# A change to a kernel

A Trainium2 kernel in raw Bass. Each change is traced through the code before it is run; then its result is given, and at the end why.

## The inputs

From the reference program:

~~~python
kernel_name = 'mk_xattn_seq_d4_seqx_r4_6c9fbd'
~~~

The reference program's inputs, by name, type and shape:

~~~text
x: float32 [16, 128, 512]
ctx_2048: float32 [16, 128, 512]
mask_1x1xSxS2_fc1: float32 [1, 1, 128, 128]
mask_Bx1xSxS2_ff1: float32 [16, 1, 128, 128]
mask_Bx1xSxS2_ff0: float32 [16, 1, 128, 128]
mask_BxS2_ik0: int32 [16, 128]
L0_xattn_ln1_s: float32 [512]
L0_xattn_ln1_b: float32 [512]
L0_xattn_w_qkv: float32 [512, 1536]
L0_xattn_b_qkv: float32 [1536]
L0_xattn_w_ao: float32 [512, 512]
L0_xattn_b_ao: float32 [512]
L0_xattn_ln2_s: float32 [512]
L0_xattn_ln2_b: float32 [512]
L0_xattn_w_q: float32 [512, 512]
L0_xattn_b_q: float32 [512]
L0_xattn_w_kv: float32 [512, 1024]
L0_xattn_b_kv: float32 [1024]
L0_xattn_w_co: float32 [512, 512]
L0_xattn_b_co: float32 [512]
L0_xattn_ln3_s: float32 [512]
L0_xattn_ln3_b: float32 [512]
L0_xattn_w1: float32 [512, 2048]
L0_xattn_b1: float32 [2048]
L0_xattn_w2: float32 [2048, 512]
L0_xattn_b2: float32 [512]
L1_xattn_Wq: float32 [512, 512]
L1_xattn_bq: float32 [512]
L1_xattn_Wk: float32 [512, 128]
L1_xattn_bk: float32 [128]
L1_xattn_Wv: float32 [512, 128]
L1_xattn_bv: float32 [128]
L1_xattn_Wo: float32 [512, 512]
L1_xattn_bo: float32 [512]
L1_xattn_gamma: float32 [512]
L1_xattn_beta: float32 [512]
L2_xattn_ln1_w: float32 [512]
L2_xattn_ln1_b: float32 [512]
L2_xattn_ln2_w: float32 [512]
L2_xattn_ln2_b: float32 [512]
L2_xattn_maa_x: float32 [512]
L2_xattn_maa_w1: float32 [512, 160]
L2_xattn_maa_w2: float32 [5, 32, 512]
L2_xattn_maa_stack: float32 [1, 5, 512]
L2_xattn_time_decay: float32 [512]
L2_xattn_td_w1: float32 [512, 64]
L2_xattn_td_w2: float32 [64, 512]
L2_xattn_u: float32 [32, 16, 1]
L2_xattn_Wr: float32 [512, 512]
L2_xattn_Wk: float32 [512, 512]
L2_xattn_Wv: float32 [512, 512]
L2_xattn_Wg: float32 [512, 512]
L2_xattn_Wo: float32 [512, 512]
L2_xattn_gn_w: float32 [512]
L2_xattn_gn_b: float32 [512]
L2_xattn_ffn_maa_k: float32 [512]
L2_xattn_ffn_maa_r: float32 [512]
L2_xattn_Wfk: float32 [512, 512]
L2_xattn_Wfr: float32 [512, 512]
L2_xattn_Wfv: float32 [512, 512]
L3_xattn_q_w: float32 [512, 512]
L3_xattn_q_b: float32 [512]
L3_xattn_kv_w: float32 [512, 1024]
L3_xattn_kv_b: float32 [1024]
L3_xattn_out_w: float32 [512, 512]
L3_xattn_out_b: float32 [512]
L3_xattn_postnorm_w: float32 [512]
L3_xattn_mlp_w1: float32 [512, 2048]
L3_xattn_mlp_b1: float32 [2048]
L3_xattn_mlp_w2: float32 [2048, 512]
L3_xattn_mlp_b2: float32 [512]
~~~

## The kernel

This version passes the check below. Parts that the changes do not touch are left out, as marked.

~~~python
from contextlib import ExitStack
import numpy as np
import concourse.bass as bass
from concourse import mybir
F32 = mybir.dt.float32
I32 = mybir.dt.int32
ALU = mybir.AluOpType
ACT = mybir.ActivationFunctionType
AX = mybir.AxisListType
B = 16
T = 128
D = 512
C = D // 128
SL = 2
NIT = B // SL
TT = SL * T
# ... lines 17 to 20 left out
NMIX = 5
DD = 64
# ... lines 23 to 35 stand in the diff
        engine.wait_ge(sem, count)
class Ring:
    def __init__(self, name, sem, banks, items):
        assert len(items) % len(banks) == 0
        self.banks, self.items = banks, {item: n for n, item in enumerate(items)}
# ... lines 41 to 45 left out
    def bank(self, item):
        return self.banks[self.index(item)]
    def full_sem(self, item):
        return self.full[self.index(item)]
    def free_sem(self, item):
        return self.free[self.index(item)]
# ... lines 52 to 57 left out
    def uses_with(self, it, item):
        return it * self.per_bank + self.items[item] // len(self.banks) + 1
    def wait_free(self, engine, it, start=None, read=()):
        need = {}
        for item in read:
# ... lines 63 to 65 left out
        for bank, uses in need.items():
# ... lines 67 to 75 left out
        if item in self.ahead:
# ... lines 77 to 82 left out
    def uses_with(self, it, item):
        return self.uses_before(it, item) + 1
# ... lines 85 to 106 left out
def bcast(ap, shape, axis):
    return ap.unsqueeze(axis).to_broadcast(shape)
def sequences(engine, it):
    return [it * SL + k if isinstance(it, int) else engine.snap(it * SL + k) for k in range(SL)]
def row_stats(nc, dve, rows, stats, touched, sems, it, eps, mean_square=False):
# ... lines 112 to 119 left out
    if mean_square:
        nc.vector.tensor_tensor(stats[:, :, 8:9], stats[:, :, 6:7], stats[:, :, 6:7], ALU.mult).then_inc(var_done, 1)
        dve.wait_ge(var_done, it * 2 + 1)
        nc.vector.scalar_tensor_tensor(stats[:, :, 9:10], stats[:, :, 8:9], eps, stats[:, :, 7:8],
                                       ALU.add, ALU.add).then_inc(var_done, 1)
    else:
        nc.vector.tensor_scalar(stats[:, :, 9:10], stats[:, :, 7:8], eps, None, ALU.add).then_inc(var_done, 2)
def rstd_on_pool(nc, pool, stats, rstd, minus_half, var_done, rstd_done, it):
# ... lines 128 to 134 stand in the diff
    NK = 2 * T if latent else T
    KB = NK // 128
    NH = 32 if grouped else 16
    HD = D // NH
    U = 2 * SL if grouped or latent else SL
    UPS = U // SL
    HU = NH // UPS
    DVE_COPIES, ACT_COPIES = (0, 1), (2, 3)
    PARTS = 2
    HP = HU // PARTS
    scale = cfg["scale"]
    Wq, Wk, Wv, Wo = weights
    ident, minus_half = const["ident"], const["minus_half"]
# ... lines 148 to 164 stand in the diff
        def ps(name, shape):
            return stack.enter_context(nc.psum_tensor(f"{kind}_{name}", shape, F32))
        sem = Semaphores(nc, kind, stack)
        x = sb("x", [128, SL, D])
        xres = sb("xres", [128, SL, D])
        xn = sb("xn", [128, SL, D]) if normed else None
# ... lines 171 to 183 stand in the diff
        S = sb("scores", [128, 2, 16, 128])
        negmax = sb("negmax", [128, 2, HU])
        rowsum = sb("rowsum", [128, SL, NH])
# ... lines 187 to 218 stand in the diff
        block = stack.enter_context(nc.Block())
        @block.sync
        def _(sp):
            def load(it, after=None):
# ... lines 223 to 232 left out
                for k in range(SL):
# ... lines 234 to 249 left out
                    else:
                        sp.dma_start(msk[:, k, :], mask[seq[k]]).then_inc(mask_loaded[k], 16)
            def store(it):
                seq = sequences(sp, it)
                for k in range(SL):
                    if grouped:
                        sp.wait_ge(y_done, it * SL + k + 1)
                    else:
# ... lines 258 to 263 stand in the diff
                load(it + 1, after=it)
                store(it)
            store(NIT - 1)
            sp.wait_ge(stored, 16 * B)
        @block.gpsimd
        def _(pool):
            def norm_scale(it):
                rstd_on_pool(nc, pool, stats, rstd, minus_half, norm_sems[2], rstd_done, it)
# ... lines 272 to 280 stand in the diff
                if kind == "self" and isinstance(it, int) and it == 0:
                    const["rows_load"].wait(pool)
                for k in range(SL):
# ... lines 284 to 286 left out
                    elif not isinstance(it, int) or it > 0:
                        pool.wait_ge(pj.free_sem(("out", k)), pj.uses_with(it - 1, ("out", k)))
                    nc.gpsimd.tensor_tensor(xres[:, k, :], x[:, k, :], row(cfg["bo"]), ALU.add)\
                        .then_inc(xres_done, 1)
                if normed:
                    add_bias(it, 0, 0)
                    if not last:
                        norm_scale(it + 1)
                    for part in range(1, PARTS):
# ... lines 296 to 301 stand in the diff
            if grouped:
                norm_scale(NIT - 1)
        @block.scalar
        def _(act):
# ... lines 306 to 310 left out
            def rows_features(it):
                for k in range(SL):
                    act.wait_ge(pj.full_sem(("x", k)), pj.uses_with(it, ("x", k)))
                    nc.scalar.copy(src_t[:, :, k, NK - T:NK],
                                   pj.bank(("x", k))[:, :].rearrange("p (c t) -> p c t", c=C))\
# ... lines 316 to 350 stand in the diff
                    nc.scalar.copy(PT[:, r, :, :], pt.bank((u, r))[:, :].rearrange("p (i t) -> p i t", i=4))\
                        .then_inc(pt.free_sem((u, r)), 1)
            def body(it, last=False):
                for u in range(U - 1):
# ... lines 355 to 362 stand in the diff
                    queries_keys(it + 1, "q")
                if last:
                    copy_probs(it, U - 2)
                exponentials(it, U - 1)
                if not last:
                    queries_keys(it + 1, "k" if normed else "qk")
# ... lines 369 to 377 stand in the diff
            run_iterations(act, body)
        @block.vector
        def _(dve):
# ... lines 381 to 386 stand in the diff
                row_stats(nc, dve, [x[:, k, :] for k in range(SL)], stats, touched, norm_sems, it, cfg["eps"])
            def norm_apply(it):
                dve.wait_ge(rstd_done, it + 1)
                if not isinstance(it, int) or it > 0:
                    dve.wait_ge(pj.full_sem(("x", 1)), pj.uses_with(it - 1, ("x", 1)))
                for k in range(SL):
                    nc.vector.tensor_scalar(xn[:, k, :], x[:, k, :], stats[:, k, 6:7], rstd[:, k, :],
                                            ALU.subtract, ALU.mult).then_inc(xn_done, 1)
            def rows_features(it):
                for k in range(SL):
                    dve.wait_ge(pj.full_sem(("x", k)), pj.uses_with(it, ("x", k)))
                    for c in range(C):
                        last = nc.vector.tensor_scalar(src_t[:, c, k, :], pj.bank(("x", k))[:, c * 128:c * 128 + 128],
# ... lines 400 to 417 stand in the diff
                    dve.wait_ge(y_steps, it * 4 + 2 * k + 1)
                    nc.vector.tensor_tensor(xres[:, k, :], xres[:, k, :], row("g_gamma"), ALU.mult)\
# ... lines 420 to 423 left out
            def body(it, last=False):
                if not grouped:
                    for k in range(SL):
                        dve.wait_ge(mask_loaded[k], it * 16 + 16)
                        if latent:
                            wait_count(dve, scores_read, it * U)
                            nc.vector.tensor_scalar(bias[:, k, 0:T], key_mask[:, k, :], 0.0, -3.0e38,
                                                    ALU.is_equal, ALU.mult).then_inc(bias_done, 1)
                        else:
                            wait_count(dve, bias_added, it * U * PARTS)
                            nc.vector.tensor_scalar(bias[:, k, :], msk[:, k, :], 1.0, 10000.0,
                                                    ALU.subtract, ALU.mult).then_inc(bias_done, 1)
                def values(n):
# ... lines 437 to 446 stand in the diff
                    out, src = S[:, u % 2, :, :], sc[:, :, :].rearrange("p r (i t) -> p (r i) t", i=4)
                    if latent:
                        dve.wait_ge(bias_done, it * 2 + k + 1)
                        out = out.rearrange("p (a kb) t -> p a (kb t)", kb=2)
                        src = sc[:, :, :].rearrange("p r (i t) -> p (r i) t", i=2)
                        nc.vector.scalar_tensor_tensor(out, src, scale, bcast(bias[:, k, :], [128, 8, NK], 1),
                                                       ALU.mult, ALU.add).then_inc(scores_read, 1)
# ... lines 454 to 458 left out
                def row_max(u, parts=range(PARTS)):
                    for part in parts:
                        if normed:
# ... lines 462 to 486 stand in the diff
                        copy_probs(u - 1)
                    scale_and_mask(u)
# ... lines 489 to 502 left out
                    else:
# ... lines 504 to 512 left out
                        if grouped and u == 1 and not first_of_all:
# ... lines 514 to 527 stand in the diff
                    else:
                        nc.vector.tensor_tensor(o[:, k, :], pj.bank(("out", k))[:, :], xres[:, k, :], ALU.add)\
# ... lines 530 to 541 left out
        def _(pe):
# ... lines 543 to 584 left out
            def body(it, last=False):
                def begin(item):
                    wait_count(pe, pj.free_sem(item), pj.uses_before(it, item))
                def project_values():
                    kv = ctx_sb if kind in ("cross", "group") else src_t
                    for n in range(v_items):
                        begin(("v", n))
                        k, kb = n // KB, n % KB
                        for c in range(C):
                            product = nc.tensor.matmul(pj.bank(("v", n))[:, 0:vw], kv[:, c, k, kb * 128:kb * 128 + 128],
                                                    Wv[:, c, :], start=c == 0, stop=c == C - 1)
                        product.then_inc(pj.full_sem(("v", n)), 1)
                def scores(u):
# ... lines 598 to 611 stand in the diff
                                m = i + (4 // KB) * (u % UPS)
                                product = nc.tensor.matmul(sc[:, r, i * NK:(i + 1) * NK],
                                                        q_t[32 * r:32 * r + 32, m, k * T:k * T + T],
                                                        k_t[32 * r:32 * r + 32, m, k * NK:(k + 1) * NK],
                                                        start=True, stop=True)
# ... lines 617 to 626 stand in the diff
                    pe.wait_ge(pt.free_sem((u, r)), pt.uses_with(it, (u, r)))
                    if r == 0:
                        if u % UPS == 0:
                            begin(("pv", k))
                        if u == 0:
# ... lines 632 to 650 stand in the diff
                    own_weights.wait(pe, 3)
                project_values()
                for u in range(U):
# ... lines 654 to 657 left out
                        transpose_probs(u, 1)
# ... lines 659 to 665 stand in the diff
                        project(it + 1)
# ... lines 667 to 683 stand in the diff
                    product.then_inc(pj.full_sem(("out", k)), 1)
# ... lines 685 to 687 left out
def mlp_phase(nc, cfg, const, x_in, x_out, x_res, weights, own_weights, next_weights):
    name, rms = cfg["name"], cfg["rms"]
    W1, W2 = weights
    ident, minus_half, vec, row = const["ident"], const["minus_half"], const["vec"], const["row"]
    with ExitStack() as stack:
        def sb(n, shape):
            return stack.enter_context(nc.sbuf_tensor(f"{name}_{n}", shape, F32))
        sem = Semaphores(nc, name, stack)
# ... lines 696 to 712 left out
        stored = sem("stored")
# ... lines 714 to 781 left out
            def normalise(it):
                for k in range(SL):
                    dve.wait_ge(x_loaded[k], it * 16 + 16)
                row_stats(nc, dve, [x[:, k, :] for k in range(SL)], stats, touched, norm_sems, it, cfg["eps"],
                          mean_square=rms)
                dve.wait_ge(rstd_done, it + 1)
                for k in range(SL):
                    if not isinstance(it, int) or it > 0:
                        dve.wait_ge(px.full_sem(("x", k)), px.uses_with(it - 1, ("x", k)))
                    if rms:
                        nc.vector.tensor_scalar(xn[:, k, :], x[:, k, :], rstd[:, k, :], None, ALU.mult)\
                            .then_inc(xn_done, 1)
                    else:
                        nc.vector.tensor_scalar(xn[:, k, :], x[:, k, :], stats[:, k, 6:7], rstd[:, k, :],
                                                ALU.subtract, ALU.mult).then_inc(xn_done, 1)
# ... lines 797 to 844 left out
def recurrence_phase(nc, const, x_in, x_out, ctx, state_t, weights, own_weights, next_weights):
    W, maa_w1, maa_w2a, maa_w2b, td_w1, td_w2 = weights
    ident, minus_half, vec, row = const["ident"], const["minus_half"], const["vec"], const["row"]
    MIX_AT = {1: 0, 0: 1, 2: 2, 3: 3, 4: 4}
    JH = HS // 2
    UNITS = [(m, jh) for m in range(C) for jh in range(2)]
    NU = len(UNITS)
    with ExitStack() as stack:
        def sb(n, shape, dt=F32):
            return stack.enter_context(nc.sbuf_tensor(f"rec_{n}", shape, dt))
        def ps(n, shape):
            return stack.enter_context(nc.psum_tensor(f"rec_{n}", shape, F32))
        sem = Semaphores(nc, "rec", stack)
# ... lines 858 to 875 left out
        k_t = sb("k_t", [128, SL, C, T])
# ... lines 877 to 882 left out
        A = sb("A", [128, JH, T])
        S = [sb(f"S{i}", [128, JH, T]) for i in range(2)]
# ... lines 885 to 915 left out
        stored = sem("stored")
# ... lines 917 to 1369 left out
            def begin(ring, s, item, read=()):
                ring.wait_free(pe, s.it, (item, s.k), [(other, s.k) for other in read])
            def done(ring, s, item, last):
                last.then_inc(ring.full_sem((item, s.k)), 1)
            def transpose(ring, s, item, src):
                for c in range(C):
                    last = nc.tensor.transpose(ring.bank((item, s.k))[:, c * 128:c * 128 + 128], src(c), ident)
                done(ring, s, item, last)
# ... lines 1378 to 1552 left out
    def __init__(self, sem, name, pairs, late=()):
        self.loads = [(sem(f"weights_{name}{n}"), dst, src, n in late) for n, (dst, src) in enumerate(pairs)]
    def start(self, engine, late=False):
        for loaded, dst, src, is_late in self.loads:
            if is_late == late:
                engine.dma_start(dst, src).then_inc(loaded, 16)
    def wait(self, engine, which=None):
        for loaded, *_ in self.loads if which is None else [self.loads[which]]:
            engine.wait_ge(loaded, 16)
def build(nc, a, out):
    with ExitStack() as stack:
        def sb(name, shape, dt=F32):
            return stack.enter_context(nc.sbuf_tensor(name, shape, dt))
        def sem(name):
            return stack.enter_context(nc.semaphore(name))
        rows_between = [nc.dram_tensor(f"rows_{n}", (B, T, D), F32, kind="Internal").ap() for n in "ABCDEF"]
        offsets, width = {}, 0
# ... lines 1570 to 1572 left out
        vectors = sb("vectors", [128, width])
        rows = sb("rows", [128, len(ROWS), D])
# ... lines 1575 to 1583 stand in the diff
        }
        def view(region, parts):
            at, out = 0, []
# ... lines 1587 to 1596 left out
        A_w = view(region_a, square)
        A_load = WeightLoad(sem, "A", list(zip(A_w, [a[f"A_w{i}"] for i in "qkvo"])), late=range(4))
        C_w, C_load = load("C", region_a, mlp, [a["C_w1"], a["C_w2"]])
# ... lines 1600 to 1602 left out
        E_load = WeightLoad(sem, "E", list(zip(E_w[:10], E_sources)) + [
# ... lines 1604 to 1609 left out
        memset_done = sem("memset_done")
# ... lines 1611 to 1639 stand in the diff
            recurrence_phase(nc, const, rD, rE, a["s0"], a["state_t"],
                             (W, E_w[8], maa_w2a, maa_w2b, E_w[9], td_w2), E_load, F_load)
# ... lines 1642 to 1648 stand in the diff
def layout(i):
    g = {k: np.asarray(v) for k, v in i.items()}
    def w(m):
        return m.reshape(-1, 128, m.shape[1]).transpose(1, 0, 2)
    def cols(v):
        return v.reshape(-1, 128).T
    L0, L1, L2, L3 = (f"L{n}_xattn_" for n in range(4))
    qkv, kv = g[L0 + "w_qkv"], g[L0 + "w_kv"]
    bqkv, bkv = g[L0 + "b_qkv"], g[L0 + "b_kv"]
# ... lines 1658 to 1679 stand in the diff
        "x": g["x"], "ctx_t": ctx.reshape(B, T, C, 128).transpose(0, 3, 2, 1),
        "state_t": ctx[:, 0:2, :].reshape(B, 2, C, 128).transpose(0, 3, 1, 2),
# ... lines 1682 to 1684 left out
        "vectors": np.concatenate([cols(vec[n]) for n, _ in VECTORS], axis=1),
        "rows": np.concatenate([row[n] for n in ROWS]).reshape(1, -1),
# ... lines 1687 to 1701 stand in the diff
    return {k: np.ascontiguousarray(v) for k, v in a.items()}
# ... lines 1703 to 1713 left out
~~~

## The check

Each version is built for the chip and then run in the instruction-level simulator with its race detector on. The run must end, and the outputs must be finite and agree with the reference within bounds. A version can fail by a data race, a semaphore race, a deadlock, NaN or inf, wrong values, a read of memory that it has not written, or a refusal by the build. The simulator fills memory that was never written with NaN and refuses most reads of bytes that still belong to an earlier tile.

## Change 1, to the kernel above

~~~diff
--- before.py
+++ after.py
@@ -23,13 +23,13 @@
 HS = 16
 NHR = D // HS
 HPT = 128 // HS
-VECTORS = [("ln1_s", 4), ("ln1_b", 4), ("b_q0", 4), ("b_k0", 4), ("b_v0", 4),
-           ("ln2_s", 4), ("ln2_b", 4), ("b_q1", 4), ("b_k1", 4), ("b_v1", 4),
+VECTORS = [("ln1_s", 4), ("ln1_b", 4), ("b_q0", 4), ("b_k0", 4),
+           ("ln2_s", 4), ("ln2_b", 4), ("b_q1", 4), ("b_k1", 4),
            ("ln3_s", 4), ("ln3_b", 4), ("b1", 16),
-           ("g_bq", 4), ("g_bk", 1), ("g_bv", 4),
+           ("g_bq", 4), ("g_bk", 1),
            ("r_ln1_w", 4), ("r_ln1_b", 4), ("r_ln2_w", 4), ("r_ln2_b", 4), ("maa_x", 4),
            ("maa_stack", 20), ("time_decay", 4), ("u", 4), ("ffn_k", 4), ("ffn_r", 4),
-           ("p_bq", 4), ("p_bk", 4), ("p_bv", 4), ("p_norm", 4), ("p_b1", 16)]
+           ("p_bq", 4), ("p_bk", 4), ("p_norm", 4), ("p_b1", 16)]
 ROWS = ["b_ao", "b_co", "b2", "g_bo", "g_gamma", "g_beta", "gn_w", "gn_b", "p_bo", "p_b2"]
 def wait_count(engine, sem, count):
     if not isinstance(count, int) or count > 0:
@@ -128,7 +128,7 @@
     pool.wait_ge(var_done, it * 2 + 2)
     nc.gpsimd.tensor_tensor(rstd[:, :, 0:1], stats[:, :, 9:10], minus_half[:, 0:SL].unsqueeze(2), ALU.pow)\
         .then_inc(rstd_done, 1)
-def attention_phase(nc, cfg, const, x_in, x_out, ctx_t, mask, weights, own_weights, next_weights):
+def attention_phase(nc, cfg, const, x_in, x_out, ctx_t, mask, value_bias, weights, own_weights, next_weights):
     kind = cfg["kind"]
     normed = kind in ("self", "cross")
     grouped, latent = kind == "group", kind == "latent"
@@ -148,17 +148,15 @@
     vec, row = const["vec"], const["row"]
     def early_transposes(u):
         return latent or grouped and u > 0
-    def blocks(u):
-        out = []
-        for r in range(4):
-            for i in range(4):
-                if grouped:
-                    out.append(((4 * (r % 2) + i) * 4 + 2 * (u % 2) + r // 2, 0))
-                elif latent:
-                    out.append((4 * (2 * (u % 2) + i // 2) + r, i % 2))
-                else:
-                    out.append((4 * i + r, 0))
-        return out
+    def slots(b):
+        return [4 * r + b for r in range(4)]
+    def head_slots(j):
+        first = 4 * (j % 4) + KB * (j // 4)
+        return slice(first, first + KB)
+    def sum_column(u, j):
+        if grouped:
+            return (2 * (u % 2) + j // 8) * 8 + 2 * (j % 4) + j // 4 % 2
+        return 8 * (u % UPS) + j if latent else j
     with ExitStack() as stack:
         def sb(name, shape, dt=F32):
             return stack.enter_context(nc.sbuf_tensor(f"{kind}_{name}", shape, dt))
@@ -171,13 +169,14 @@
         stats = sb("stats", [128, SL, 10])
         rstd = sb("rstd", [128, SL, 1])
         touched = sb("touched", [128, 1])
+        v_bias = sb("v_bias", [128, D])
         src_t = sb("src_t", [128, C, SL, NK])
         ctx_sb = sb("ctx_t", [128, C, SL, T]) if kind in ("cross", "group") else None
         q_t = sb("q_t", [128, C, TT])
-        k_t = sb("k_t", [128, 1 if grouped else C, SL * NK])
-        k_diag = sb("k_diag", [128, SL, 8, T]) if grouped else None
+        k_t = sb("k_t", [128, C, SL * NK]) if not grouped else None
+        k_pair = sb("k_pair", [128, SL, 2, T]) if grouped else None
         vw = 128 if grouped else D
-        v = sb("v", [128, SL, KB, vw])
+        v = sb("v", [128, SL, KB, 256 if grouped else D])
         msk = sb("mask", [128, SL, NK]) if not latent else None
         bias = sb("bias", [128, SL, NK]) if not grouped else None
         key_mask = sb("key_mask", [128, SL, T], I32) if latent else None
@@ -187,32 +186,37 @@
         rinv = sb("rinv", [128, SL, NH])
         PT = sb("probs_t", [128, 4, 4, 128])
         o = sb("o", [128, SL, D])
+        ri = sb("ri", [128, D])
+        rinv_by_feature = sb("rinv_by_feature", [128, SL, D])
         o_t = sb("o_t", [128, SL, C, T])
         sc = ps("sc", [128, 4, BANK])
         pj_banks = [ps(f"pj{i}", [128, BANK]) for i in range(2)]
         pt_banks = [ps(f"pt{i}", [128, BANK]) for i in range(2)]
         k_items = v_items = 4 if latent else 2
-        early_ot = [("pv", 0), ("ot", 0)] if U == 4 else []
+        early_ot = [("pv", 0), ("ri", 0)] if U == 4 else []
         pj = AheadRing("pj", sem, pj_banks, before=[("v", n) for n in range(v_items)] + early_ot,
                        ahead=[("x", 0), ("x", 1), ("q", 0), ("q", 1)] + [("k", n) for n in range(k_items)],
-                       after=[(w, k) for w in ("pv", "ot", "out") for k in range(SL) if (w, k) not in early_ot])
+                       after=[item for item in [("pv", 0), ("ri", 0), ("pv", 1), ("ri", 1), ("out", 0), ("out", 1)]
+                              if item not in early_ot])
         pt = Ring("pt", sem, pt_banks, [(u, r) for u in range(U) for r in range(4)])
         x_loaded = [sem(f"x_loaded{k}") for k in range(SL)]
         ctx_loaded = [sem(f"ctx_loaded{k}") for k in range(SL)]
         mask_loaded = [sem(f"mask_loaded{k}") for k in range(SL)]
         stored = sem("stored")
+        v_bias_loaded = sem("v_bias_loaded")
         norm_sems = (sem("stat_done"), sem("aggr_done"), sem("var_done"))
         rstd_done = sem("rstd_done")
         xn_done = sem("xn_done")
         xres_done = sem("xres_done")
         bias_done = sem("bias_done")
-        diag_done = sem("diag_done")
+        padded = sem("padded")
         scores_ready = sem("scores_ready")
         scores_read = sem("scores_read")
         bias_added = sem("bias_added")
         max_done = sem("max_done")
         exp_done = sem("exp_done")
         rinv_done = sem("rinv_done")
+        rinv_spread = sem("rinv_spread")
         y_steps = sem("y_steps")
         y_done = sem("y_done")
         stack.callback(sem.clear)
@@ -258,6 +262,7 @@
                         sp.wait_ge(pj.free_sem(("out", k)), pj.uses_with(it, ("out", k)))
                     sp.dma_start(x_out[seq[k]], o[:, k, :]).then_inc(stored, 16)
             load(0)
+            sp.dma_start(v_bias[:, :], value_bias.to_broadcast([128, D])).then_inc(v_bias_loaded, 16)
             load(1, after=0)
             store(0)
             with sp.Fori(1, NIT - 1) as it:
@@ -272,9 +277,15 @@
             def add_bias(it, u, part):
                 pool.wait_ge(bias_done, it * 2 + u + 1)
                 pool.wait_ge(scores_read, it * U + u + 1)
-                at = slice(part * HP, (part + 1) * HP)
-                nc.gpsimd.tensor_tensor(S[:, u, at, :], S[:, u, at, :], bcast(bias[:, u, :], [128, HP, T], 1),
+                half = S[:, u, :, :].rearrange("p (r h) t -> p r h t", r=4)[:, :, 2 * part:2 * part + 2, :]
+                nc.gpsimd.tensor_tensor(half, half,
+                                        bias[:, u, :].unsqueeze(1).unsqueeze(1).to_broadcast([128, 4, 2, T]),
                                         ALU.add).then_inc(bias_added, 1)
+            def spread_inverse(it, k):
+                pool.wait_ge(rinv_done, it * 2 + k + 1)
+                by_head = bcast(rinv[:, k, :], [128, NH, HD], 2)
+                nc.gpsimd.tensor_tensor(rinv_by_feature[:, k, :].rearrange("p (h d) -> p h d", h=NH),
+                                        by_head, bcast(const["ones"][:, 0:NH], [128, NH, HD], 2), ALU.mult).then_inc(rinv_spread, 1)
             def body(it, last=False):
                 if grouped and not (isinstance(it, int) and it == 0):
                     norm_scale(it - 1)
@@ -296,6 +307,8 @@
                         add_bias(it, 0, part)
                     for part in range(PARTS):
                         add_bias(it, 1, part)
+                for k in range(SL):
+                    spread_inverse(it, k)
             if normed:
                 norm_scale(0)
             run_iterations(pool, body)
@@ -316,35 +329,27 @@
                         .then_inc(pj.free_sem(("x", k)), 1)
             def queries_keys(it, part=("q", "k")):
                 for w, n_items, bias_name in (("q", 2, cfg["bq"]), ("k", k_items, cfg["bk"])):
-                    for n in range(n_items if w in part else 0):
+                    for n in range(n_items if w in part and not (w == "k" and grouped) else 0):
                         act.wait_ge(pj.full_sem((w, n)), pj.uses_with(it, (w, n)))
                         bank = pj.bank((w, n))
-                        if w == "k" and grouped:
-                            last = nc.scalar.activation(k_t[:, 0, n * T:(n + 1) * T], bank[:, 0:T],
-                                                        ACT.Identity, bias=vec(bias_name, 0))
-                        else:
-                            per = 1 if w == "k" and latent else 2
-                            width = TT if w == "q" else SL * NK
-                            dst = q_t if w == "q" else k_t
-                            for i in range(per):
-                                last = nc.scalar.activation(dst[:, n * per + i, :], bank[:, i * width:(i + 1) * width],
-                                                            ACT.Identity, bias=vec(bias_name, n * per + i))
+                        per = 1 if w == "k" and latent else 2
+                        width = TT if w == "q" else SL * NK
+                        dst = q_t if w == "q" else k_t
+                        for i in range(per):
+                            last = nc.scalar.activation(dst[:, n * per + i, :], bank[:, i * width:(i + 1) * width],
+                                                        ACT.Identity, bias=vec(bias_name, n * per + i))
                         last.then_inc(pj.free_sem((w, n)), 1)
             def exponentials(it, u):
                 if u % UPS == 0:
                     wait_count(act, rinv_done, it * 2)
-                for j, h in enumerate([h for h, kb in blocks(u) if kb == 0]):
+                for j in range(HU):
                     if j % HP == 0:
                         act.wait_ge(max_done, (it * U + u) * PARTS + j // HP + 1)
-                    nc.scalar.activation(S[:, u % 2, j * KB:(j + 1) * KB, :], S[:, u % 2, j * KB:(j + 1) * KB, :],
-                                         ACT.Exp, bias=negmax[:, u % 2, j:j + 1],
-                                         accum_out=rowsum[:, u // UPS, h:h + 1]).then_inc(exp_done, 1)
-            def output_features(it, k):
-                act.wait_ge(pj.full_sem(("ot", k)), pj.uses_with(it, ("ot", k)))
-                for c in range(C):
-                    last = nc.scalar.activation(o_t[:, k, c, :], pj.bank(("ot", k))[:, c * 128:c * 128 + 128],
-                                                ACT.Identity, bias=vec(cfg["bv"], c))
-                last.then_inc(pj.free_sem(("ot", k)), 1)
+                    at = head_slots(j)
+                    nc.scalar.activation(S[:, u % 2, at, :], S[:, u % 2, at, :],
+                                         ACT.Exp, bias=negmax[:, u % 2, at.start // KB:at.start // KB + 1],
+                                         accum_out=rowsum[:, u // UPS, sum_column(u, j):sum_column(u, j) + 1])\
+                        .then_inc(exp_done, 1)
             def copy_probs(it, u):
                 for r in ACT_COPIES:
                     act.wait_ge(pt.full_sem((u, r)), pt.uses_with(it, (u, r)))
@@ -355,8 +360,6 @@
                     if not normed and u > 0:
                         copy_probs(it, u - 1)
                     exponentials(it, u)
-                if early_ot:
-                    output_features(it, 0)
                 if not normed and not last:
                     rows_features(it + 1)
                 if normed and not last:
@@ -369,9 +372,6 @@
                 if not last:
                     copy_probs(it, U - 2)
                 copy_probs(it, U - 1)
-                if not early_ot:
-                    output_features(it, 0)
-                output_features(it, 1)
             if not normed:
                 rows_features(0)
             queries_keys(0)
@@ -381,6 +381,10 @@
             if latent:
                 nc.vector.memset(bias[:, :, T:NK], 0.0).then_inc(y_steps, 1)
                 dve.wait_ge(y_steps, 1)
+            if grouped:
+                nc.vector.memset(v[:, :, :, :], 0.0).then_inc(padded, 1)
+                dve.wait_ge(padded, 1)
+            dve.wait_ge(v_bias_loaded, 16)
             def norm_stats(it):
                 for k in range(SL):
                     dve.wait_ge(x_loaded[k], it * 16 + 16)
@@ -400,18 +404,21 @@
                                                        vec(cfg["ln_s"], c), vec(cfg["ln_b"], c), ALU.mult, ALU.add)
                     last.then_inc(pj.free_sem(("x", k)), 1)
             def key_blocks(it):
-                for k in range(SL):
-                    dve.wait_ge(pj.free_sem(("k", k)), pj.uses_with(it, ("k", k)))
-                    wait_count(dve, scores_ready, it * U)
-                    nc.vector.tensor_tensor(k_diag[:, k, :, :], bcast(k_t[:, 0, k * T:k * T + T], [128, 8, T], 1),
-                                            bcast(const["head_mask"], [128, 8, T], 2), ALU.mult)\
-                        .then_inc(diag_done, 1)
+                wait_count(dve, scores_ready, it * U)
+                for k in range(SL):
+                    dve.wait_ge(pj.full_sem(("k", k)), pj.uses_with(it, ("k", k)))
+                    for i in range(2):
+                        last = nc.vector.tensor_scalar(k_pair[:, k, i, :], pj.bank(("k", k))[:, 0:T],
+                                                       vec(cfg["bk"], 0), const["parity"][:, i:i + 1],
+                                                       ALU.add, ALU.mult)
+                    last.then_inc(pj.free_sem(("k", k)), 1)
             def output_stats(it):
                 for k in range(SL):
                     dve.wait_ge(pj.free_sem(("out", k)), pj.uses_with(it, ("out", k)))
                 row_stats(nc, dve, [xres[:, k, :] for k in range(SL)], stats, touched, norm_sems, it, cfg["eps"])
             def output_norm(it):
                 dve.wait_ge(rstd_done, it + 1)
+                wait_count(dve, stored, it * 32)
                 for k in range(SL):
                     nc.vector.tensor_scalar(xres[:, k, :], xres[:, k, :], stats[:, k, 6:7], rstd[:, k, :],
                                             ALU.subtract, ALU.mult).then_inc(y_steps, 1)
@@ -437,10 +444,16 @@
                     dve.wait_ge(pj.full_sem(("v", n)), pj.uses_with(it, ("v", n)))
                     bank = pj.bank(("v", n))
                     if grouped:
-                        dst, src = v[:, n, 0, :], bank[:, 0:128]
+                        for i in range(2):
+                            pairs = "p (a i d) -> p a i d"
+                            last = nc.vector.tensor_tensor(
+                                v[:, n, 0, :].rearrange(pairs, i=2, d=32)[:, :, i, 16 * i:16 * i + 16],
+                                bank[:, 0:128].rearrange(pairs, i=2, d=16)[:, :, i, :],
+                                v_bias[:, 0:128].rearrange(pairs, i=2, d=16)[:, :, i, :], ALU.add)
+                        last.then_inc(pj.free_sem(("v", n)), 1)
                     else:
-                        dst, src = v[:, n // KB, n % KB, :], bank[:, :]
-                    nc.vector.tensor_copy(dst, src).then_inc(pj.free_sem(("v", n)), 1)
+                        nc.vector.tensor_tensor(v[:, n // KB, n % KB, :], bank[:, :], v_bias[:, :], ALU.add)\
+                            .then_inc(pj.free_sem(("v", n)), 1)
                 def scale_and_mask(u):
                     k = u // UPS
                     dve.wait_ge(scores_ready, it * U + u + 1)
@@ -462,25 +475,26 @@
                             dve.wait_ge(bias_added, (it * U + u) * PARTS + part + 1)
                         else:
                             dve.wait_ge(scores_read, it * U + u + 1)
-                        nc.vector.tensor_reduce(out=negmax[:, u % 2, part * HP:(part + 1) * HP],
-                                                in_=S[:, u % 2, part * HP * KB:(part + 1) * HP * KB, :]
-                                                .rearrange("p (h b) t -> p h (b t)", b=KB),
+                        heads = slice(part * HP // 4, (part + 1) * HP // 4)
+                        nc.vector.tensor_reduce(out=negmax[:, u % 2, :].rearrange("p (r h) -> p r h", r=4)[:, :, heads],
+                                                in_=S[:, u % 2, :, :].rearrange("p (r h b) t -> p r h (b t)", r=4, b=KB)
+                                                [:, :, heads, :],
                                                 op=ALU.max, axis=AX.X, negate=True).then_inc(max_done, 1)
                 def copy_probs(u):
                     for r in DVE_COPIES:
                         dve.wait_ge(pt.full_sem((u, r)), pt.uses_with(it, (u, r)))
                         nc.vector.tensor_copy(PT[:, r, :, :], pt.bank((u, r))[:, :].rearrange("p (i t) -> p i t", i=4))\
                             .then_inc(pt.free_sem((u, r)), 1)
-                def normalise(k):
+                def invert_sums(k):
                     dve.wait_ge(exp_done, it * U * HU + (k + 1) * UPS * HU)
                     nc.vector.reciprocal(rinv[:, k, :], rowsum[:, k, :]).then_inc(rinv_done, 1)
-                    dve.wait_ge(rinv_done, it * 2 + k + 1)
+                def normalise(k):
+                    dve.wait_ge(pj.full_sem(("ri", k)), pj.uses_with(it, ("ri", k)))
+                    nc.vector.tensor_copy(ri[:, :], pj.bank(("ri", k))[:, :]).then_inc(pj.free_sem(("ri", k)), 1)
+                    dve.wait_ge(pj.free_sem(("ri", k)), pj.uses_with(it, ("ri", k)))
                     dve.wait_ge(pj.full_sem(("pv", k)), pj.uses_with(it, ("pv", k)))
-                    wait_count(dve, stored, it * 32)
-                    nc.vector.tensor_tensor(o[:, k, :].rearrange("p (h d) -> p h d", h=NH),
-                                            pj.bank(("pv", k))[:, :].rearrange("p (h d) -> p h d", h=NH),
-                                            bcast(rinv[:, k, :], [128, NH, HD], 2), ALU.mult)\
-                        .then_inc(pj.free_sem(("pv", k)), 1)
+                    nc.vector.tensor_tensor(o_t[:, k, :, :].rearrange("p c t -> p (c t)"), pj.bank(("pv", k))[:, :],
+                                            ri[:, :], ALU.mult).then_inc(pj.free_sem(("pv", k)), 1)
                 first_of_all = isinstance(it, int) and it == 0
                 for u in range(U):
                     if u > 0 and early_transposes(u - 1):
@@ -514,14 +528,18 @@
                             output_stats(it - 1)
                             output_norm(it - 1)
                         if u % UPS == 0:
+                            invert_sums(u // UPS - 1)
                             normalise(u // UPS - 1)
+                if grouped and not last:
+                    key_blocks(it + 1)
+                invert_sums(SL - 1)
                 copy_probs(U - 1)
                 normalise(SL - 1)
-                if grouped and not last:
-                    key_blocks(it + 1)
                 for k in range(SL):
                     dve.wait_ge(pj.full_sem(("out", k)), pj.uses_with(it, ("out", k)))
                     dve.wait_ge(xres_done, it * 2 + k + 1)
+                    if not grouped:
+                        wait_count(dve, stored, it * 32)
                     if grouped:
                         nc.vector.tensor_tensor(xres[:, k, :], pj.bank(("out", k))[:, :], xres[:, k, :], ALU.add)\
                             .then_inc(pj.free_sem(("out", k)), 1)
@@ -598,14 +616,13 @@
                     k = u // UPS
                     for item in pj.latest([("q", 0), ("q", 1)] + [("k", i) for i in range(k_items)]):
                         pe.wait_ge(pj.free_sem(item), pj.uses_with(it, item))
-                    if grouped:
-                        pe.wait_ge(diag_done, it * 2 + k + 1)
                     wait_count(pe, scores_read, it * U + u)
                     if grouped:
-                        for r in range(4):
-                            j, half = 2 * (u % 2) + r // 2, r % 2
-                            product = nc.tensor.matmul(sc[:, r, :], q_t[:, j, k * T:k * T + T],
-                                                    k_diag[:, k, 4 * half:4 * half + 4, :], start=True, stop=True)
+                        for i in range(2):
+                            for r in range(4):
+                                product = nc.tensor.matmul(sc[:, r, i * 256:(i + 1) * 256],
+                                                           q_t[32 * r:32 * r + 32, 2 * (u % 2) + i, k * T:k * T + T],
+                                                           k_pair[32 * r:32 * r + 32, k, :, :], start=True, stop=True)
                     else:
                         for i in range(4 // KB):
                             for r in range(4):
@@ -617,10 +634,10 @@
                     product.then_inc(scores_ready, 1)
                 def transpose_probs(u, r):
                     wait_count(pe, pt.free_sem((u, r)), pt.uses_before(it, (u, r)))
-                    pe.wait_ge(exp_done, it * U * HU + u * HU + (r + 1) * HU // 4)
-                    for i in range(4):
+                    pe.wait_ge(exp_done, it * U * HU + u * HU + (4 * (r // 2 + 1) if latent else 4 * (r + 1)))
+                    for i, slot in enumerate(slots(r)):
                         product = nc.tensor.transpose(pt.bank((u, r))[:, i * 128:i * 128 + 128],
-                                                   S[:, u % 2, 4 * r + i, :], ident)
+                                                   S[:, u % 2, slot, :], ident)
                     product.then_inc(pt.full_sem((u, r)), 1)
                 def weigh_values(u, r):
                     k = u // UPS
@@ -632,19 +649,23 @@
                             for item in pj.latest([("v", n) for n in range(v_items)]):
                                 if pj.index(item) != pj.index(("pv", 0)):
                                     pe.wait_ge(pj.free_sem(item), pj.uses_with(it, item))
-                    for i, (h, kb) in enumerate(blocks(u)[4 * r:4 * r + 4]):
-                        f = (h // 4) * HD if grouped else h * HD
-                        product = nc.tensor.matmul(pj.bank(("pv", k))[:, h * HD:(h + 1) * HD], PT[:, r, i, :],
-                                                v[:, k, kb, f:f + HD], start=kb == 0, stop=kb == KB - 1)
+                    first = not (grouped or latent) or r % 2 == 0
+                    final = not (grouped or latent) or r % 2 == 1
+                    chunk = r if normed else 2 * (u % 2) + r // 2
+                    for i in range(4):
+                        f = (2 * i + r % 2) * 32 if grouped else (4 * chunk + i) * 32
+                        product = nc.tensor.matmul(
+                            pj.bank(("pv", k))[32 * i:32 * i + 32, chunk * 128:chunk * 128 + 128],
+                            v[:, k, r % 2 if latent else 0, f:f + 32], PT[:, r, i, :], start=first, stop=final)
                     if u % UPS == UPS - 1 and r == 3:
                         product.then_inc(pj.full_sem(("pv", k)), 1)
-                def transpose_output(k):
-                    begin(("ot", k))
-                    pe.wait_ge(pj.free_sem(("pv", k)), pj.uses_with(it, ("pv", k)))
+                def spread_sums(k):
+                    begin(("ri", k))
+                    pe.wait_ge(rinv_spread, it * 2 + k + 1)
                     for c in range(C):
-                        product = nc.tensor.transpose(pj.bank(("ot", k))[:, c * 128:c * 128 + 128],
-                                                   o[:, k, c * 128:c * 128 + 128], ident)
-                    product.then_inc(pj.full_sem(("ot", k)), 1)
+                        product = nc.tensor.transpose(pj.bank(("ri", k))[:, c * 128:c * 128 + 128],
+                                                      rinv_by_feature[:, k, c * 128:c * 128 + 128], ident)
+                    product.then_inc(pj.full_sem(("ri", k)), 1)
                 scores(0)
                 if isinstance(it, int) and it == 0:
                     own_weights.wait(pe, 2)
@@ -659,7 +680,7 @@
                     if u + 1 < U:
                         scores(u + 1)
                     if u + 2 == U and early_ot:
-                        transpose_output(0)
+                        spread_sums(0)
                         if not last:
                             transpose_rows(it + 1)
                     if u + 2 == U and not last:
@@ -667,17 +688,17 @@
                     if not early_transposes(u):
                         transpose_probs(u, 0)
                         transpose_probs(u, 1)
+                    if normed and u == 1:
+                        spread_sums(0)
                     for r in (2, 3):
                         weigh_values(u, r - 2)
                         transpose_probs(u, r)
                     weigh_values(u, 2)
                     weigh_values(u, 3)
-                if not early_ot:
-                    transpose_output(0)
-                transpose_output(1)
+                spread_sums(1)
                 for k in range(SL):
                     begin(("out", k))
-                    pe.wait_ge(pj.free_sem(("ot", k)), pj.uses_with(it, ("ot", k)))
+                    pe.wait_ge(pj.free_sem(("pv", k)), pj.uses_with(it, ("pv", k)))
                     for c in range(C):
                         product = nc.tensor.matmul(pj.bank(("out", k))[:, :], o_t[:, k, c, :], Wo[:, c, :],
                                                 start=c == 0, stop=c == C - 1)
@@ -1575,9 +1596,11 @@
         ident = sb("ident", [128, 128])
         head_mask = sb("head_mask", [128, HPT])
         minus_half = sb("minus_half", [128, NHR])
+        parity = sb("parity", [128, 2])
+        ones = sb("ones", [128, NHR])
         region_a = sb("region_a", [128, 8 * C * D + C * (NMIX * DM + DD) + 3 * D])
         const = {
-            "ident": ident[:, :], "minus_half": minus_half, "head_mask": head_mask[:, :],
+            "ident": ident[:, :], "minus_half": minus_half, "head_mask": head_mask[:, :], "parity": parity, "ones": ones,
             "vec": lambda name, c: vectors[:, offsets[name] + c:offsets[name] + c + 1],
             "row": lambda name: rows[:, ROWS.index(name), :],
             "sel_dram": a["sel"],
@@ -1611,29 +1634,31 @@
         with nc.Block() as block:
             @block.sync
             def _(sp):
-                pairs = [(vectors[:, :], a["vectors"]), (ident[:, :], a["ident"]), (head_mask[:, :], a["head_mask"])]
+                pairs = [(vectors[:, :], a["vectors"]), (ident[:, :], a["ident"]), (head_mask[:, :], a["head_mask"]),
+                         (parity[:, :], a["parity"])]
                 for dst, src in pairs:
                     sp.dma_start(dst, src).then_inc(setup, 16)
                 sp.wait_ge(setup, 16 * len(pairs))
             @block.gpsimd
             def _(pool):
                 nc.gpsimd.memset(minus_half[:, :], -0.5).then_inc(memset_done, 1)
+                nc.gpsimd.memset(ones[:, :], 1.0).then_inc(memset_done, 1)
         SELF = dict(kind="self", scale=32 ** -0.5, eps=1e-5, ln_s="ln1_s", ln_b="ln1_b", bq="b_q0", bk="b_k0",
-                    bv="b_v0", bo="b_ao")
+                    bo="b_ao")
         CROSS = dict(kind="cross", scale=32 ** -0.5, eps=1e-5, ln_s="ln2_s", ln_b="ln2_b", bq="b_q1", bk="b_k1",
-                     bv="b_v1", bo="b_co")
-        GROUP = dict(kind="group", scale=16 ** -0.5, eps=1e-6, bq="g_bq", bk="g_bk", bv="g_bv", bo="g_bo")
-        LATENT = dict(kind="latent", scale=1.0 / 32, bq="p_bq", bk="p_bk", bv="p_bv", bo="p_bo")
+                     bo="b_co")
+        GROUP = dict(kind="group", scale=16 ** -0.5, eps=1e-6, bq="g_bq", bk="g_bk", bo="g_bo")
+        LATENT = dict(kind="latent", scale=1.0 / 32, bq="p_bq", bk="p_bk", bo="p_bo")
         ctx_t = a["ctx_t"]
         rA, rB, rC, rD, rE, rF = rows_between
         with nc.sbuf_tensor("region_b", [128, 4 * C * D], F32) as region_b:
             B_w, B_load = load("B", region_b, square, [a[f"B_w{i}"] for i in "qkvo"])
             D_w, D_load = load("D", region_b, [(C, D), (C, 128), (C, 128), (C, D)], [a[f"D_w{i}"] for i in "qkvo"])
-            attention_phase(nc, SELF, const, a["x"], rA, ctx_t, a["mask_self"], A_w, A_load, B_load)
-            attention_phase(nc, CROSS, const, rA, rB, ctx_t, a["mask_cross"], B_w, B_load, C_load)
+            attention_phase(nc, SELF, const, a["x"], rA, ctx_t, a["mask_self"], a["bv_self"], A_w, A_load, B_load)
+            attention_phase(nc, CROSS, const, rA, rB, ctx_t, a["mask_cross"], a["bv_cross"], B_w, B_load, C_load)
             mlp_phase(nc, dict(name="mlp", rms=False, eps=1e-5, ln_s="ln3_s", ln_b="ln3_b", b1="b1", b2="b2"),
                       const, rB, rC, None, C_w, C_load, D_load)
-            attention_phase(nc, GROUP, const, rC, rD, ctx_t, a["mask_group"], D_w, D_load, E_load)
+            attention_phase(nc, GROUP, const, rC, rD, ctx_t, a["mask_group"], a["bv_group"], D_w, D_load, E_load)
         with nc.sbuf_tensor("F_query_key", [128, 2 * C * D], F32) as F_query_key:
             F_w, F_load = load("F", F_query_key, square[:2], [a["F_wq"], a["F_wk"]])
             W = dict(zip(rec_names, E_w))
@@ -1642,7 +1667,7 @@
             with nc.sbuf_tensor("F_value_out", [128, 2 * C * D], F32) as F_value_out:
                 late_w = view(F_value_out, square[2:])
                 F_load.loads += WeightLoad(sem, "F_late", list(zip(late_w, [a["F_wv"], a["F_wo"]])), late=(0, 1)).loads
-                attention_phase(nc, LATENT, const, rE, rF, ctx_t, a["key_mask"], F_w + late_w, F_load,
+                attention_phase(nc, LATENT, const, rE, rF, ctx_t, a["key_mask"], a["bv_latent"], F_w + late_w, F_load,
                                 G_load)
         mlp_phase(nc, dict(name="pmlp", rms=True, eps=1e-6, ln_s="p_norm", b1="p_b1", b2="p_b2"),
                   const, rF, out, rE, G_w, G_load, None)
@@ -1658,22 +1683,24 @@
     pkv, pbkv = g[L3 + "kv_w"], g[L3 + "kv_b"]
     ctx = g["ctx_2048"]
     gq = g[L1 + "Wq"].reshape(D, 8, 4, 16).transpose(0, 2, 1, 3).reshape(D, D)
+    go = g[L1 + "Wo"].reshape(8, 4, 16, D).transpose(1, 0, 2, 3).reshape(D, D)
     gbq = g[L1 + "bq"].reshape(8, 4, 16).transpose(1, 0, 2).reshape(D)
-    gbv = np.broadcast_to(g[L1 + "bv"].reshape(8, 1, 16), (8, 4, 16)).reshape(D)
+    gbv = np.pad(g[L1 + "bv"], (0, D - 128))
     vec = {
-        "ln1_s": g[L0 + "ln1_s"], "ln1_b": g[L0 + "ln1_b"], "b_q0": bqkv[:D], "b_k0": bqkv[D:2 * D], "b_v0": bqkv[2 * D:],
-        "ln2_s": g[L0 + "ln2_s"], "ln2_b": g[L0 + "ln2_b"], "b_q1": g[L0 + "b_q"], "b_k1": bkv[:D], "b_v1": bkv[D:],
+        "ln1_s": g[L0 + "ln1_s"], "ln1_b": g[L0 + "ln1_b"], "b_q0": bqkv[:D], "b_k0": bqkv[D:2 * D],
+        "ln2_s": g[L0 + "ln2_s"], "ln2_b": g[L0 + "ln2_b"], "b_q1": g[L0 + "b_q"], "b_k1": bkv[:D],
         "ln3_s": g[L0 + "ln3_s"], "ln3_b": g[L0 + "ln3_b"], "b1": g[L0 + "b1"],
-        "g_bq": gbq, "g_bk": g[L1 + "bk"], "g_bv": gbv,
+        "g_bq": gbq, "g_bk": g[L1 + "bk"],
         "r_ln1_w": g[L2 + "ln1_w"], "r_ln1_b": g[L2 + "ln1_b"], "r_ln2_w": g[L2 + "ln2_w"], "r_ln2_b": g[L2 + "ln2_b"],
         "maa_x": g[L2 + "maa_x"], "maa_stack": g[L2 + "maa_stack"].reshape(-1), "time_decay": g[L2 + "time_decay"],
         "u": g[L2 + "u"].reshape(-1), "ffn_k": g[L2 + "ffn_maa_k"], "ffn_r": g[L2 + "ffn_maa_r"],
-        "p_bq": g[L3 + "q_b"], "p_bk": pbkv[0::2], "p_bv": pbkv[1::2], "p_norm": g[L3 + "postnorm_w"],
+        "p_bq": g[L3 + "q_b"], "p_bk": pbkv[0::2], "p_norm": g[L3 + "postnorm_w"],
         "p_b1": g[L3 + "mlp_b1"],
     }
     row = {"b_ao": g[L0 + "b_ao"], "b_co": g[L0 + "b_co"], "b2": g[L0 + "b2"], "g_bo": g[L1 + "bo"],
            "g_gamma": g[L1 + "gamma"], "g_beta": g[L1 + "beta"], "gn_w": g[L2 + "gn_w"], "gn_b": g[L2 + "gn_b"],
            "p_bo": g[L3 + "out_b"], "p_b2": g[L3 + "mlp_b2"]}
+    bv = {"self": bqkv[2 * D:], "cross": bkv[D:], "group": gbv, "latent": pbkv[1::2]}
     p = np.arange(128)
     sel = (p[:, None, None] == (p[None, None, :] // HS) * HS + np.arange(HS)[None, :, None]).astype(np.float32)
     a = {
@@ -1687,15 +1714,18 @@
         "ident": np.eye(128, dtype=np.float32),
         "head_mask": (p[:, None] // HS == np.arange(HPT)[None, :]).astype(np.float32),
         "sel": sel.reshape(128, HS * 128),
+        "parity": (p[:, None] // HS % 2 == np.arange(2)[None, :]).astype(np.float32),
         "A_wq": w(qkv[:, :D]), "A_wk": w(qkv[:, D:2 * D]), "A_wv": w(qkv[:, 2 * D:]), "A_wo": w(g[L0 + "w_ao"]),
         "B_wq": w(g[L0 + "w_q"]), "B_wk": w(kv[:, :D]), "B_wv": w(kv[:, D:]), "B_wo": w(g[L0 + "w_co"]),
         "C_w1": w(g[L0 + "w1"]), "C_w2": w(g[L0 + "w2"]),
-        "D_wq": w(gq), "D_wk": w(g[L1 + "Wk"]), "D_wv": w(g[L1 + "Wv"]), "D_wo": w(g[L1 + "Wo"]),
+        "D_wq": w(gq), "D_wk": w(g[L1 + "Wk"]), "D_wv": w(g[L1 + "Wv"]), "D_wo": w(go),
         "maa_w1": w(g[L2 + "maa_w1"]), "maa_w2": g[L2 + "maa_w2"].reshape(NMIX * DM, D),
         "td_w1": w(g[L2 + "td_w1"]), "td_w2": g[L2 + "td_w2"],
         "F_wq": w(g[L3 + "q_w"]), "F_wk": w(pkv[:, 0::2]), "F_wv": w(pkv[:, 1::2]), "F_wo": w(g[L3 + "out_w"]),
         "G_w1": w(g[L3 + "mlp_w1"]), "G_w2": w(g[L3 + "mlp_w2"]),
     }
+    for kind, bias in bv.items():
+        a["bv_" + kind] = bias.reshape(1, D)
     for name, key in (("k", "Wk"), ("v", "Wv"), ("r", "Wr"), ("g", "Wg"), ("o", "Wo"),
                       ("fk", "Wfk"), ("fr", "Wfr"), ("fv", "Wfv")):
         a["E_w" + name] = w(g[L2 + key].T)
~~~

### Trace

**Step 1. Hunks in order.**
- VECTORS and `vec`: four value biases dropped.
- Signature: `value_bias` added. `blocks` becomes `slots`, `head_slots`, `sum_column`.
- Buffers: `v_bias`, `ri`, `rinv_by_feature`, `k_pair` added. Grouped `v` becomes 256 wide, `k_diag` goes, and `k_t` is None when grouped.
- `pj` items: `ot` becomes `ri`, in order pv0, ri0, pv1, ri1, out0, out1.
- Semaphores: `diag_done` removed; `v_bias_loaded`, `padded`, `rinv_spread` added.
- SP loads `v_bias`. Pool gets strided `add_bias` and `spread_inverse`.
- ACT: grouped k and `output_features` removed, `exponentials` reindexed.
- DVE: memset, `key_blocks`, `values`, `row_max`, `invert_sums`, `normalise`, moved `stored` waits.
- PE: grouped scores, transposes, `weigh_values`, `spread_sums`.
- Setup and layout: `parity`, `ones`, `go`, `bv_*`.

**Step 2. Does head order survive, normed kinds?** HU=16, KB=1. Scores put head 4i+r in slot 4r+i. `head_slots(j)` gives slot 4*(j%4)+j//4, so r=j%4, i=j//4 and head j; `sum_column` returns j. For j=6: slot 9, r=2, i=1, head 6. `slots(b)` gathers heads 4b+r; `weigh_values` uses chunk b and f=(4b+i)*32, output partitions 32i. Feature order is head*32+d, which `w(Wo)` expects.

**Step 3. Latent.** Slot is 4r+2i+kb. `head_slots(j)` starts at 4*(j%4)+2*(j//4), two slots long; column 8*(u%2)+j equals head 4*(2*(u%2)+i)+r. `negmax` index is start//2 = 2r+i, the `(r h)` layout with h=2. Bank b holds i=b//2, kb=b%2; PE waits for 4*(b//2+1) exponentials, exactly i's heads for every r. `v[:, k, r % 2, ...]` picks kb. These agree.

**Step 4. Grouped.** `gq` makes chunk g, partition kv*16+d. Row group r holds kv 2r and 2r+1; `k_pair` zeroes one parity each. Slot is 4r+2i+par, with g=2*(u%2)+i. For u=1, j=13: slot 7, r=1, b=3, g=3, kv=3; `sum_column` = (2+1)*8+2+1=27=3*8+3. `values` puts kv 2a+i at column (2a+i)*32+16i, and `f=(2*i + r%2)*32` reads it. Even and odd r accumulate into the two halves of 32 rows. `go` permutes Wo to (g, kv, d). The zeros in `v` come from the memset, awaited through `padded`, and later writes touch only the data halves.

**Step 5. Do the `start` flags destroy an open sum?** The Trainium skill's PSUM page says the first matmul clears bits over bank × written quadrants. Quadrant i of pv sees r=0 start, r=1 accumulate, r=2 start in another chunk, r=3 accumulate. No start falls between a pair. Normed matmuls never accumulate. Score row tiles write separate banks `sc[:, r]`, so different row tiles do not share a bank.

**Step 6. Max parts.** Normed part 0 takes h 0..1 of every r; `add_bias` takes `2 * part:2 * part + 2`, the same slots, and j 0..7 are b 0..1. Latent part 0 takes h=0, j 0..3. Counts per unit remain 2 maxima and HU exponentials.

**Step 7. Ring order, normed.** PE at u=0 runs `project(it + 1)` before weighing; then pv0, at u=1 `spread_sums(0)`, pv1, `spread_sums(1)`, out0, out1. That is the list order. The full index code is left out; consecutive items alternate two banks by the printed ring, so pv and ri sit apart. pv1 waits pv0's free, made by `normalise(0)`. That waits ri0, which needs only `rinv_spread`, from `invert_sums(0)` placed just before. Could Pool be stuck? `spread_inverse` follows all `add_bias` calls and `norm_scale(it + 1)`; the latter already precedes `add_bias(it, 0, 1)`, so the statistics precede unit 1. ri0 also sits after transposes (1,0) and (1,1), needing unit 1's maxima on DVE before `normalise(0)`; those placement lines are partly left out.

**Step 8. Ring order with U=4.** v items, pv0, ri0, ahead, pv1, ri1, out. PE at u=2 issues `spread_sums(0)`, rows, projection, then pv1: same order. Does grouped key freeing on DVE deadlock? pv1 waits k0 free, now from `key_blocks(it + 1)`. DVE reaches it after u=3, before `copy_probs(3)`. Unit 3's scores were issued before projection, and `copy_probs(2)` needs early transposes only. k full needs q free from ACT after `exponentials(3)`, whose maxima DVE made already. So the move before `copy_probs(U - 1)` is what keeps the queue running.

**Step 9. Reuse across trips.** `k_pair` for it+1 waits `scores_ready` at (it+1)*4: all four units read. `rinv[:, k]` is rewritten only after DVE waited ri full, which follows Pool's read. Pool rewrites `rinv_by_feature` after `rinv_done` of the next trip; DVE had then seen PE's transposes finish. `ri` is read by DVE after an explicit wait on its copy's increment, which the VectorE page requires for a same-engine read-after-write. `o_t` is rewritten after the previous out was full. PE's out waits pv free, which the `o_t` write increments. `o`: non-grouped adds wait `stored` it*32; grouped `output_norm(it-1)` waits (it-1)*32. For it=4, the stores of trips 0..2 give 96, matching.

**Step 10. Grouped Pool cycle?** Pool's body starts with `norm_scale(it - 1)`, met by DVE at u=1; `spread_inverse` is needed at u=2. xres also follows the store enabled at u=1. This closes forward.

**Step 11. New operands.** `key_blocks` has one PSUM tensor and two fp32 `[P,1]` scalars. `normalise` and `values` read one PSUM and one SBUF tensor. Pool touches SBUF only. `parity` is awaited in `setup`; `ones` is memset by Pool, a phase earlier. `v_bias` is loaded once and DVE waits 16. Each `bv_*` row has 512 values. A bias added to v survives because normalised weights sum to one.

**Step 12. Space, latent phase.** DM is left out; the two maa_w2 pieces plus td_w2 in `3 * D` suggest 32. Then region_a is 75,264 B, rows 20,480, vectors and constants 1,388, F weights 32,768: 129,900. Phase: x, xres, q_t, o, spread, o_t 24,576; src_t, k_t, v 24,576; bias and mask 3,072; scores and PT 24,576; `ri` and `v_bias` 4,096; small tensors 412: 81,308. Total 211,208 against about 212,800 (about 208 KiB). It fits by about 1,600 B, narrowly. Cross: 129,900+76,256 is smaller.

**Step 13. Weighing.** No fault was found. The remaining doubts are the narrow latent space, with the limit stated as approximate, and the left-out placement of unit 1's maxima. The riskiest new access is PE's read of `rinv_by_feature`, closed by `pe.wait_ge(rinv_spread, it * 2 + k + 1)`. The forecast is a pass.

Verdict before the run: it passes the check (chance of passing: 77 in 100).

### Result

The version passed the check. It also gave the right result on a Trainium2 chip.

## Why change 1 passed

A near version failed with a data race:

~~~text
RaceCondition: Single-core race (core 0)
WRITE(group_o) without proper synchronization with prior op READ(group_o) that updates group_stored to 208, but this WRITE only waited on group_stored >= 192. The prior op is SDMA packets on HWDGE queue of SP (qSPDynamicHW) engines 0,1,2,3,4,5,6,7,8,9,10,11,12,13,14,15 (#211 on engine 0).
Prior Instruction I-3858 :  SP DMACopy out=[dt.float32@rows_D_set:R[SP_tmp_3856][[512, 128], [1, 512]], R64[SP_bcreg1_lo:SP_bcreg1_hi]] in=[dt.float32@group_o_set:[[1024, 128], [1, 512]], R64[SP_bcreg1_lo:SP_bcreg1_hi]] queue=qSPDynamicHW mode=Copy oob_is_err=True cce_op=AluOpType.bypass single_packet=False ant_dge_precooked=True  update:S[group_stored]+=16
[cut]
~~~

From that version to this one:

~~~diff
--- before.py
+++ after.py
@@ -419,4 +419,5 @@
             def output_norm(it):
                 dve.wait_ge(rstd_done, it + 1)
+                wait_count(dve, stored, it * 32)
                 for k in range(SL):
                     nc.vector.tensor_scalar(xres[:, k, :], xres[:, k, :], stats[:, k, 6:7], rstd[:, k, :],
@@ -1683,4 +1684,5 @@
     ctx = g["ctx_2048"]
     gq = g[L1 + "Wq"].reshape(D, 8, 4, 16).transpose(0, 2, 1, 3).reshape(D, D)
+    go = g[L1 + "Wo"].reshape(8, 4, 16, D).transpose(1, 0, 2, 3).reshape(D, D)
     gbq = g[L1 + "bq"].reshape(8, 4, 16).transpose(1, 0, 2).reshape(D)
     gbv = np.pad(g[L1 + "bv"], (0, D - 128))
@@ -1717,5 +1719,5 @@
         "B_wq": w(g[L0 + "w_q"]), "B_wk": w(kv[:, :D]), "B_wv": w(kv[:, D:]), "B_wo": w(g[L0 + "w_co"]),
         "C_w1": w(g[L0 + "w1"]), "C_w2": w(g[L0 + "w2"]),
-        "D_wq": w(gq), "D_wk": w(g[L1 + "Wk"]), "D_wv": w(g[L1 + "Wv"]), "D_wo": w(g[L1 + "Wo"]),
+        "D_wq": w(gq), "D_wk": w(g[L1 + "Wk"]), "D_wv": w(g[L1 + "Wv"]), "D_wo": w(go),
         "maa_w1": w(g[L2 + "maa_w1"]), "maa_w2": g[L2 + "maa_w2"].reshape(NMIX * DM, D),
         "td_w1": w(g[L2 + "td_w1"]), "td_w2": g[L2 + "td_w2"],
~~~

The easiest place to break was the reuse of `o` in the grouped phase. Before the change, `normalise` wrote `o` for every kind after `wait_count(dve, stored, it * 32)`. In a grouped phase that wait also covered the later output step on the same engine. The change makes `normalise` write `o_t` instead, and the replacement wait stands under `if not grouped:`. Grouped `o` would have lost its protection without the line `wait_count(dve, stored, it * 32)` in `output_norm`.

The near version lacks that line. Its message names a WRITE to `group_o` against a store that reads it and lifts `group_stored` to 208, while the writer had waited only for 192. Each store adds 16 and each trip has two, so 208 is the thirteenth store: trip 6, `k` 0. The writer is likely `output_norm(7)`, which needs 7 × 32 = 224. The lines of `output_norm` that write `o` are left out, and so is the source of the 192.

The rule comes from the message and from the DMA page: the full completion count shows that the store has finished with its bytes, and a lower count does not. The wait restores it. Elsewhere `rinv_spread` and the `ri` and `pv` counts order the new accesses, and the `key_blocks` placement keeps the queue running.

The trace in hindsight. The forecast was right. Step 9 decided it: it tied grouped `o` to the `stored` wait in `output_norm` and counted 96 for trips 0 to 2, which is 3 × 32.

Three of its details are false. Step 5, "Normed matmuls never accumulate": the `pv` ones do not, but `project_values` accumulates over `c` with `start=c == 0`. Step 7, ri0 "needs only `rinv_spread`": `spread_sums` first runs `begin(("ri", k))`, which waits for the earlier uses of that bank, and the step itself then adds the two transposes. Step 12, cross "76,256": the printed shapes give 76,252 bytes. The latent total of 211,208 recounts, given the guessed DM of 32.

Step 7 rested on left-out ring and maxima lines, step 10 on left-out Pool waits. The pass settles the space doubt and the placement doubt for the build and this run. The correct chip result is separate evidence.

To carry over. When a rewrite makes a buffer's usual writer write elsewhere, find the store-completion wait that went with it, and check that each remaining writer of that buffer, in every kind of phase, still waits for the earlier trip's stores.
